# A change to a kernel

A Trainium2 kernel in raw Bass. Each change is traced through the code before it is run; then its result is given, and at the end why.

## The inputs

From the reference program:

~~~python
kernel_name = 'mk_decoder_postln_d1_seqx_r8_951b7f'
~~~

The reference program's inputs, by name, type and shape:

~~~text
x: float32 [32, 64, 256]
ctx_512: float32 [32, 64, 64]
L0_attn_Wq: float32 [256, 256]
L0_attn_Wk: float32 [256, 256]
L0_attn_Wv: float32 [256, 256]
L0_attn_Wg: float32 [256, 256]
L0_attn_Wp: float32 [256, 256]
L0_xattn_Wq: float32 [2048, 256]
L0_xattn_w_kc_q: float32 [16, 128, 192]
L0_xattn_w_kc_kv: float32 [16, 128, 64]
L0_xattn_W_qr: float32 [16, 192, 64]
L0_xattn_W_kr: float32 [16, 64, 64]
L0_xattn_Wo: float32 [256, 2048]
L0_ffn_gate_weight: float32 [32, 256]
L0_ffn_gate_up_proj: float32 [32, 192, 256]
L0_ffn_down_proj: float32 [32, 256, 96]
L0_ffn_layer_alpha: float32 []
~~~

## The kernel

This version passes the check below. Parts that the changes do not touch are left out, as marked.

~~~python
from contextlib import ExitStack
import numpy as np
import concourse.bass as bass
from concourse import mybir
F32 = mybir.dt.float32
F32R = mybir.dt.float32r
I32 = mybir.dt.int32
ALU = mybir.AluOpType
ACT = mybir.ActivationFunctionType
AX = mybir.AxisListType.X
P = 128
D = 256
KC = D // P
SEQ = 64
TOKENS = 32 * SEQ
TILES = 4
BT = TILES * P
BLOCKS = TOKENS // BT
SEQS = BT // SEQ
PAIRS = 8
QUADS = PAIRS // 2
SLOTS = 3 * QUADS
DC = 64
DQ = 192
HALF = DQ // 2
EXPERTS = 32
INTER = 96
TOPK = 8
TAU = 0.05
GROUP = 4
ROWS = GROUP * INTER // P
SHARE = INTER // ROWS
GROUPS = EXPERTS // GROUP
GW = GROUP * INTER
LN_EPS = 1e-5
RMS_EPS = float(np.finfo(np.float32).eps)
RSQRT_SEED = 1597463007.0
def build(nc, a, out, c_dram):
    ctx = ExitStack()
    sb = lambda stack, name, shape, dt=F32: stack.enter_context(nc.sbuf_tensor(name, shape, dt))
    sem = lambda name: ctx.enter_context(nc.semaphore(name))
    x2T_all = sb(ctx, "x2T_all", [P, KC, TOKENS])
    c_all = sb(ctx, "c_all", [P, BLOCKS * TILES, EXPERTS])
    ident = sb(ctx, "ident", [P, P])
# ... lines 45 to 63 left out
    u_w = sb(att, "u_w", [P, PAIRS, D])
    roped = sb(att, "roped", [P, 8, BT])
    kv = sb(att, "kv", [P, SEQS, DC])
    kt = sb(att, "kt", [P, SEQS, DC])
    bd = sb(att, "bd", [P, SEQS, P])
    bdT = sb(att, "bdT", [P, SEQS, P])
    prod = sb(att, "prod", [P, 4, BT])
    x1 = sb(att, "x1", [P, TILES, D])
    x2T = sb(att, "x2T", [P, KC, BT])
    gate_w = sb(att, "gate_w", [P, KC, EXPERTS])
    rev_index = sb(att, "rev_index", [P, EXPERTS])
# ... lines 75 to 79 left out
    rs = sb(att, "rs", [P, 8, TILES])
    prod2 = sb(att, "prod2", [P, 2, BT])
    ss = small[:, 0:4]
    nt = small[:, 12:24].rearrange("p (k t) -> p k t", t=4)
# ... lines 84 to 105 left out
    ffn = ExitStack()
    f_raw = sb(ffn, "f_raw", [P, 2, KC * 2 * GW + ROWS * D])
    f_hi = sb(ffn, "f_hi", [P, 2, KC * 2 * GW + ROWS * D], F32R)
    f_lo = sb(ffn, "f_lo", [P, 2, KC * 2 * GW + ROWS * D], F32R)
    cT = sb(ffn, "cT", [P, TOKENS])
    cb = sb(ffn, "cb", [P, 2, TOKENS])
    y_hi = sb(ffn, "y_hi", [P, KC, TOKENS], F32R)
    y_lo = sb(ffn, "y_lo", [P, KC, TOKENS], F32R)
    sg = sb(ffn, "sg", [P, 2, BT])
    su = sb(ffn, "su", [P, 2, BT])
    hc = sb(ffn, "hc", [P, 2, BT])
    h_hi = sb(ffn, "h_hi", [P, 3, BT], F32R)
    h_lo = sb(ffn, "h_lo", [P, 3, BT], F32R)
    res = sb(ffn, "res", [P, BLOCKS, TILES, D])
    fst = sb(ffn, "fst", [P, TILES, 6])
    fsm = sb(ffn, "fsm", [P, 32])
# ... lines 122 to 124 left out
    ffn.close()
    acc = x2T_all
    GU = KC * 2 * GW
    def gate_up(w, kc, gu, j):
        o = (kc * 2 + gu) * GW + j * P
        return w[:, o:o + P]
    def down(w, j, m):
        o = GU + j * D + m * P
        return w[:, o:o + P]
    ps = ctx.enter_context(nc.psum_tensor("ps", [P, 8, 512], F32))
    bank = lambda i: ps[:, i, :]
    KV_BANKS = (3, 5)
    FIRST_KV_BANKS = (4, 5)
    LOGITS = ps[:, 7, 0:TILES * EXPERTS]
    m_bank = lambda g, h: 4 + (g + h) % 2
    lq_bank = lambda b, g, j: 0 if g == QUADS - 1 and j == 1 and b < BLOCKS - 1 else 4 + 2 * j
    score_bank = lambda b: 2 if b < BLOCKS - 1 else 0
    turn_bank = lambda b: 2 - score_bank(b)
    made = lambda i: (prod[:, 0:2], prod[:, 2:4], prod2[:, 0:2])[i % 3]
    a_pair = lambda a, k: a[:, k % KC, k // KC // 2].rearrange("p (r h j c) -> p r h j c", h=2, j=2, c=32)[:, :, :, k // KC % 2]
    a_psum = lambda k: ps[:, k % 4, 0:384].rearrange("p (r h c) -> p r h c", h=2, c=32)
    LAST_LOGITS = ps[:, 4, 0:TILES * EXPERTS]
    s_ident, s_tables = sem("ident_loaded"), sem("tables_loaded")
# ... lines 148 to 180 left out
    s_own_v, s_kprod = sem("vector_own_steps"), sem("kv_products_ready")
# ... lines 182 to 187 left out
    s_g, s_up = sem("gate_in_psum"), sem("up_in_psum")
    s_sg, s_su, s_hc = sem("silu_ready"), sem("silu_up_ready"), sem("hidden_ready")
    s_hhi, s_hlo = sem("hidden_hi_ready"), sem("hidden_lo_ready")
    s_d, s_acc = sem("down_step_done"), sem("accumulated")
    s_res_end = sem("last_tiles_ready")
    s_ft, s_scale, s_res, s_out = sem("ffn_out_in_psum"), sem("final_scale_ready"), sem("result_ready"), sem("result_stored")
    class Own:
        def __init__(self, eng, s):
            self.eng, self.s, self.n = eng, s, 0
        def step(self, ins):
            ins.then_inc(self.s, 1)
            self.n += 1
            return self.n
        def need(self, n=None):
            self.eng.wait_ge(self.s, self.n if n is None else n)
        def restart(self):
            self.need()
            self.eng.sem_clear(self.s)
            self.n = 0
    def split_matmuls(pe, dst, l_hi, l_lo, r_hi, r_lo, first, last, check=False):
        pe.matmul(dst, l_hi, r_hi, start=first, stop=False, skip_group_check=check)
        pe.matmul(dst, l_hi, r_lo, start=False, stop=False, skip_group_check=check)
        return pe.matmul(dst, l_lo, r_hi, start=False, stop=last, skip_group_check=check)
    def rsqrt(dve, own, value, y, t, half):
        own.need()
        own.step(dve.tensor_scalar(y.bitcast(I32), value.bitcast(I32), -0.5, RSQRT_SEED, ALU.mult, ALU.add))
        for _ in range(3):
            own.need()
            own.step(dve.scalar_tensor_tensor(out=t, in0=y, scalar=half, in1=y, op0=ALU.mult, op1=ALU.mult))
            own.need()
            own.step(dve.scalar_tensor_tensor(out=y, in0=t, scalar=1.5, in1=y, op0=ALU.add, op1=ALU.mult))
# ... lines 219 to 233 left out
    STEPS = 2 * BLOCKS * ROWS
    NB = 2 * BLOCKS
    FIRST_ORDER = ((0, 0), (0, 1), (0, 2), (1, 0), (1, 1), (0, 3), (1, 2), (1, 3))
    LAST_ORDER = ((0, 0), (0, 1), (0, 2), (1, 0), (1, 1), (1, 2), (0, 3), (1, 3))
    def turn_of(nb, first, last=False):
        return FIRST_ORDER[nb] if first else LAST_ORDER[nb] if last else (nb // BLOCKS % 2, nb % BLOCKS)
    def place(k, first, last=False):
        return (*turn_of(k // ROWS, first, last), k % ROWS)
    cols = lambda n: slice(n * BT, (n + 1) * BT)
    def over_groups(eng, body):
        body(0, True, False)
        with eng.Fori(0, GROUPS // 2 - 2) as i:
            body(i + 1, False, False)
        body(GROUPS // 2 - 1, False, True)
    C_BANKS = (2, 3, 6, 4)
    def turn_c(pe, n):
        if n == LAST:
            pe.wait_ge(s_c, BLOCKS)
        else:
            pe.wait_ge(s_kept, 32 * LAST + 1)
        for t in range(TILES):
            src = rt[:, 3, t, :] if n == LAST else c_all[:, TILES * n + t, :]
            mm = pe.transpose(ps[0:EXPERTS, C_BANKS[n], t * P:(t + 1) * P], src, ident[:])
        mm.then_inc(s_ctp, 1)
    def cT_out(act, n):
        act.wait_ge(s_q, 24 * BLOCKS)
        act.wait_ge(s_ctp, n + 1)
        act.activation(cT[0:EXPERTS, cols(n)], ps[0:EXPERTS, C_BANKS[n], :], ACT.Copy).then_inc(s_cT, 1)
    def y_hi_out(act, n):
        src = x2T[:] if n == LAST else x2T_all[:, :, cols(n)]
        if n == LAST:
            act.wait_ge(s_x2T, 4 * BLOCKS)
        else:
            act.wait_ge(s_q, 24 * BLOCKS)
            act.wait_ge(s_kept, 32 * LAST + 1)
        act.activation(y_hi[:, :, cols(n)], src, ACT.Copy).then_inc(s_yhi, 1)
    def y_lo_out(pool, n):
        src = x2T[:] if n == LAST else x2T_all[:, :, cols(n)]
        pool.wait_ge(s_yhi, n + 1)
        for m in range(KC):
            ins = pool.tensor_tensor(y_lo[:, m, cols(n)], src[:, m], y_hi[:, m, cols(n)].bitcast(F32), ALU.subtract)
        ins.then_inc(s_ylo, 1)
    def f_hi_out(act, w, part):
        s = slice(part * 768, (part + 1) * 768)
        act.activation(f_hi[:, w, s], f_raw[:, w, s], ACT.Copy).then_inc(s_fhi, 1)
    F_PARTS = 6
    f_hi_step = lambda w, first, last: (20 if first else 14) if w == 0 else 2 if last else 4
    f_lo_step = lambda w, last: 15 if w == 0 else 3 if last else 5
    def f_lo_part(eng, w, g, part):
        eng.wait_ge(s_fhi, g * 3 + part // 2 + 1)
        s = slice(part * 384, (part + 1) * 384)
        ins = eng.tensor_tensor(f_lo[:, w, s], f_raw[:, w, s], f_hi[:, w, s].bitcast(F32), ALU.subtract)
        if part == F_PARTS - 1:
            ins.then_inc(s_flo, 1)
    def h_lo_out(eng, done, k, used=True):
        eng.wait_ge(s_hhi, done + 1)
        if used:
            eng.wait_ge(s_d, done - 2)
        if eng is nc.gpsimd and k == POOL_STEPS[0]:
            eng.wait_ge(s_hlo, done)
        eng.tensor_tensor(h_lo[:, k % 3], hc[:, k % 2], h_hi[:, k % 3].bitcast(F32), ALU.subtract).then_inc(s_hlo, 1)
    X2_STEPS, LOGITS_STEP, ROUTE_STEPS, TURN_C = (2, 4), 5, (8, 8, 9, 9, 10, 10), 11
    NORM2_STEP = 1
    FINAL_BANKS = (4, 4, 4, 0)
    POOL_STEPS = range(14, 22)
    TURN_OUT_STEPS, STATS_STEPS, SCALE_STEPS, APPLY_STEPS = (15, 18, 21), (15, 18, 22), (16, 19, 23), (17, 20)
    def final_sum(n):
        f = FINAL_BANKS[n]
        return ps[:, f:f + 2, :].rearrange("p k (t d) -> p (k t) d", d=D)
    def ffn_scalar(act, x2T_out):
        def body(it, first, last):
            base = it * STEPS
            def hi(k):
                act.wait_ge(s_hc, base + k + 1)
                if not first or k >= 3:
                    act.wait_ge(s_d, base + k - 2)
                act.activation(h_hi[:, k % 3], hc[:, k % 2], ACT.Copy).then_inc(s_hhi, 1)
            for k in range(STEPS):
                act.wait_ge(s_g, base + k + 1)
                if not first or k >= 2:
                    act.wait_ge(s_su, base + k - 1)
                act.activation(sg[:, k % 2], bank(2 * (k % 2)), ACT.Silu).then_inc(s_sg, 1)
                if not first or k >= 1:
                    hi(k - 1)
                if first and k in X2_STEPS:
                    for i in range(2):
                        x2T_out(LAST, 2 * X2_STEPS.index(k) + i, 4 + i)
# ... lines 321 to 328 left out
                if 0 <= part < 3:
                    if part == 0:
                        act.wait_ge(s_fload[1], it * 32 + 32)
                    f_hi_out(act, 1, part)
                part = k - f_hi_step(0, first, last)
                if 0 <= part < 3 and not last:
                    if part == 0:
                        act.wait_ge(s_fload[0], it * 32 + 64)
                        act.wait_ge(s_d, base + (6 if first else 4) * ROWS)
                    f_hi_out(act, 0, part)
                if last and k in APPLY_STEPS:
                    final_apply(APPLY_STEPS.index(k))
            if last:
                hi(STEPS - 1)
                final_apply(2)
                final_apply(3)
        def final_apply(n):
            y = final_sum(n)
            act.wait_ge(s_scale, n + 1)
            for t in range(2 if n == LAST else TILES):
                act.activation(res[:, n, t], y[:, t], ACT.Identity, bias=fscale[:, n, 1, t:t + 1],
                               scale=fscale[:, n, 0, t:t + 1]).then_inc(s_res, 1)
        over_groups(act, body)
    def ffn_pool(pool):
        for part in range(F_PARTS):
            f_lo_part(pool, 1, 1, part)
        y_lo_out(pool, LAST)
        for part in range(F_PARTS):
            f_lo_part(pool, 0, 2, part)
        for k in POOL_STEPS:
            h_lo_out(pool, (GROUPS // 2 - 1) * STEPS + k, k)
    def ffn_sync(sp, keep_x2):
        def load(w, g):
            sp.dma_start(f_raw[:, w, 0:GU], a["L0_ffn_gate_up_proj"][g]).then_inc(s_fload[w], 16)
            sp.dma_start(f_raw[:, w, GU:], a["L0_ffn_down_proj"][g]).then_inc(s_fload[w], 16)
        def load_c(w, g, n):
            rows = c_dram[g, :, cols(n)].unsqueeze(1).broadcast_to((GROUP, SHARE, BT))
            sp.dma_start(cb[:, w, cols(n)], rows).then_inc(s_cb[w][n], 16)
        def store_c(n):
            sp.wait_ge(s_cT, n + 1)
            sp.dma_start(c_dram.rearrange("g e t -> (g e) t")[:, cols(n)], cT[0:EXPERTS, cols(n)]).then_inc(s_cdram, 16)
            sp.wait_ge(s_cdram, 16 * n + 16)
            load_c(0, 0, n)
            load_c(1, 1, n)
        sp.wait_ge(s_qr, SLOTS * BLOCKS)
        sp.wait_ge(s_q, 24 * BLOCKS)
        sp.wait_ge(s_kept, 32 * LAST + 1)
        load(0, 0)
        for n in range(LAST):
            store_c(n)
        sp.wait_ge(s_sub, 8 * LAST + 4)
        load(1, 1)
        keep_x2(LAST)
        store_c(LAST)
        with sp.Fori(0, GROUPS // 2 - 1) as it:
            for w in range(2):
                sp.wait_ge(s_flo, 2 * it + w + 1)
                load(w, 2 * it + w + 2)
            for w in range(2):
                for n in range(BLOCKS):
                    sp.wait_ge(s_hc, it * STEPS + ROWS * max(BLOCKS * w + n + 1, FIRST_ORDER.index((w, n)) + 1))
                    load_c(w, 2 * it + w + 2, n)
        for n in range(BLOCKS):
            if n == LAST:
                sp.wait_ge(s_res_end, 2)
                sp.dma_start(out[n, :, 2:4], res[:, n, 2:4]).then_inc(s_out, 16)
                sp.wait_ge(s_res, TILES * n + 2)
                sp.dma_start(out[n, :, 0:2], res[:, n, 0:2]).then_inc(s_out, 16)
            else:
                sp.wait_ge(s_res, TILES * (n + 1))
                sp.dma_start(out[n], res[:, n]).then_inc(s_out, 16)
        sp.wait_ge(s_out, 16 * (BLOCKS + 1))
    def ffn_vector(dve, own, residual2, norm2, shift_logits, route):
        dve.sem_inc(s_acc, 1)
        def final_norm(n, part):
            y = final_sum(n)
            own.need()
            if part == 0:
                for t in range(TILES):
                    dve.wait_ge(s_ft, n + 1 + (n == LAST and t >= 2))
                    own.step(dve.bn_stats(fst[:, t, :], y[:, t]))
            else:
                for t in range(TILES):
                    own.step(dve.bn_aggr(fmv[:, t, :], fst[:, t, :]))
                own.need()
                own.step(dve.tensor_scalar(fnt[:, 0], fmv[:, :, 1], LN_EPS, None, ALU.add))
                own.step(dve.tensor_scalar(fnt[:, 1], fmv[:, :, 1], LN_EPS, -0.5, ALU.add, ALU.mult))
                rsqrt4(dve, own, fnt[:, 0], fscale[:, n, 0], fnt[:, 2], fnt[:, 3], fnt[:, 1])
                own.need()
                dve.scalar_tensor_tensor(out=fscale[:, n, 1], in0=fmv[:, :, 0], scalar=-1.0, in1=fscale[:, n, 0],
                                         op0=ALU.mult, op1=ALU.mult).then_inc(s_scale, 1)
                dve.wait_ge(s_scale, n + 1)
        def body(it, first, last):
            base = it * STEPS
            def lo(k):
                h_lo_out(dve, base + k, k, not first or k >= 3)
            def accumulate(nb):
                w, n = turn_of(nb, first, last)
                if first and w == 0 and n == LAST:
                    dve.wait_ge(s_kept, 32 * LAST + 17)
                dve.wait_ge(s_d, base + ROWS * (nb + 1))
                dve.wait_ge(s_acc, it * NB + nb + 1)
                halves = 2 if last and nb == NB - 1 else 1
                for i in range(halves):
                    s = slice(i * BT // halves, (i + 1) * BT // halves)
                    a = acc[:, :, n * BT + s.start:n * BT + s.stop]
                    dve.tensor_tensor(a, a, ps[:, 6:8, s], ALU.add).then_inc(s_acc, 1)
            for k in range(STEPS):
                w, n, j = place(k, first, last)
                dve.wait_ge(s_sg, base + k + 1)
                dve.wait_ge(s_up, base + k + 1)
                dve.tensor_tensor(su[:, k % 2], sg[:, k % 2], bank(2 * (k % 2) + 1), ALU.mult).then_inc(s_su, 1)
                if j == 0:
                    dve.wait_ge(s_cb[w][n], it * 16 + 16)
                if last and k - 2 in POOL_STEPS:
                    dve.wait_ge(s_hlo, base + k - 1)
                dve.wait_ge(s_su, base + k + 1)
                dve.tensor_tensor(hc[:, k % 2], su[:, k % 2], cb[:, w, cols(n)], ALU.mult).then_inc(s_hc, 1)
                if (k - 4) % ROWS == 0 and (not first or k >= 4):
                    accumulate((k - 4) // ROWS)
                if last and k == POOL_STEPS[-1] + 2:
                    dve.wait_ge(s_hlo, base + k - 1)
                if (not first or k >= 1) and not (last and k - 1 in POOL_STEPS):
                    lo(k - 1)
                for w, g in ((1, 2 * it + 1), (0, 2 * it + 2)):
                    part = k - f_lo_step(w, last)
                    if 0 <= part < F_PARTS and not first and not (last and w == 0):
                        f_lo_part(dve, w, g, part)
                if first and k == 0:
                    residual2(LAST, 3, 6)
                if first and k in (NORM2_STEP, NORM2_STEP + 1):
                    norm2(LAST, 2 + k - NORM2_STEP)
                if first and k == LOGITS_STEP + 1:
                    shift_logits(LAST, LAST_LOGITS)
                for part in range(6):
                    if first and k == ROUTE_STEPS[part]:
                        route(LAST, part)
                if last and k in STATS_STEPS:
                    final_norm(STATS_STEPS.index(k), 0)
                if last and k in SCALE_STEPS[0:2]:
                    final_norm(SCALE_STEPS.index(k), 1)
            if last:
                lo(STEPS - 1)
                final_norm(2, 1)
                accumulate(NB - 1)
                final_norm(3, 0)
                final_norm(3, 1)
                y = final_sum(LAST)
                for t in (2, 3):
                    dve.tensor_scalar(res[:, LAST, t], y[:, t], fmv[:, t, 0:1], fscale[:, LAST, 0, t:t + 1],
                                      ALU.subtract, ALU.mult).then_inc(s_res_end, 1)
        over_groups(dve, body)
    def ffn_up(pe, it, k, first, last=False):
        base = it * STEPS
        w, n, j = place(k, first, last)
        f = 2 * (k % 2)
        if j == 0 and n == 0:
            pe.wait_ge(s_fhi, 3 * (2 * it + w) + 3)
            pe.wait_ge(s_flo, 2 * it + w + 1)
        if first and j == 0 and w == 0:
            pe.wait_ge(s_ylo, n + 1)
        if first and k == 0:
            pe.wait_ge(s_sub, 8 * BLOCKS)
        if first and k == 1:
            pe.wait_ge(s_at, 4 * BLOCKS)
        if not first or k >= 2:
            pe.wait_ge(s_su, base + k - 1)
        for gu, s in ((0, s_g), (1, s_up)):
            for kc in range(KC):
                mm = split_matmuls(pe, bank(f + gu), gate_up(f_hi[:, w], kc, gu, j), gate_up(f_lo[:, w], kc, gu, j),
                                   y_hi[:, kc, cols(n)], y_lo[:, kc, cols(n)], kc == 0, kc == KC - 1)
            mm.then_inc(s, 1)
    def ffn_tensor(pe, turn_x2, logits):
        def body(it, first, last):
            base = it * STEPS
            def dn(k):
                w, n, j = place(k, first, last)
                pe.wait_ge(s_hlo, base + k + 1)
                if first and k == 0:
                    pe.wait_ge(s_r2, 4 * BLOCKS)
                if j == 0:
                    pe.wait_ge(s_acc, it * NB + k // ROWS + 1)
                for m in range(KC):
                    mm = split_matmuls(pe, bank(6 + m), down(f_hi[:, w], j, m), down(f_lo[:, w], j, m),
                                       h_hi[:, k % 3], h_lo[:, k % 3], j == 0, j == ROWS - 1)
                mm.then_inc(s_d, 1)
            def turn_out(n):
                pe.wait_ge(s_acc, it * NB + LAST_ORDER.index((1, n)) + 2)
                if n in (1, 2):
                    pe.wait_ge(s_res, TILES * n)
                if n == LAST:
                    pe.wait_ge(s_su, base + STEPS - 1)
                f = FINAL_BANKS[n]
                for t in range(TILES):
                    if n == LAST and t == 2:
                        pe.wait_ge(s_acc, it * NB + NB + 2)
                    for m in range(KC):
                        c = n * BT + t * P
                        mm = pe.transpose(ps[:, f + t // 2, (t % 2) * D + m * P:(t % 2) * D + (m + 1) * P],
                                          acc[:, m, c:c + P], ident[:])
                    if t == TILES - 1 or n == LAST and t == 1:
                        mm.then_inc(s_ft, 1)
            for k in range(STEPS):
                if not first or k >= 2:
                    ffn_up(pe, it, k, first, last)
                    dn(k - 2)
                if first and k in X2_STEPS:
                    pe.wait_ge(s_ct, 8 * BLOCKS)
                    pe.wait_ge(s_x2T, 4 * LAST + 2 * X2_STEPS.index(k))
                    for i in range(2):
                        turn_x2(LAST, 2 * X2_STEPS.index(k) + i, 4 + i)
                if first and k == LOGITS_STEP:
                    logits(LAST, LAST_LOGITS)
                if first and k == TURN_C:
                    turn_c(pe, LAST)
                if last and k in TURN_OUT_STEPS:
                    turn_out(TURN_OUT_STEPS.index(k))
            if last:
                dn(STEPS - 2)
                dn(STEPS - 1)
                turn_out(3)
        over_groups(pe, body)
    block = ctx.enter_context(nc.Block())
    LAST = BLOCKS - 1
    def over_blocks(linear, pairs, cross):
        linear(0)
        pairs(0, False, True)
        for b in range(LAST):
            cross(b, True)
            pairs(b + 1, True, b + 1 < LAST)
        cross(LAST, False)
    @block.sync
    def _(sp):
        def load_x(b):
            sp.dma_start(xb[:], a["x"][b]).then_inc(s_xb, 16)
        def load_kv(b):
            for h in range(2):
                sp.dma_start(kv[64 * h:64 * h + 64, :, :], a["ctx_512"][b]).then_inc(s_kv, 16)
        load_x(0)
        sp.dma_start(ident[:], a["ident"]).then_inc(s_ident, 16)
        for i, name in enumerate(("L0_attn_Wq", "L0_attn_Wk", "L0_attn_Wv", "L0_attn_Wg")):
            sp.dma_start(raw_w[i], a[name]).then_inc(s_raw0[i], 16)
# ... lines 571 to 584 left out
        def keep_x2(b):
            sp.wait_ge(s_x2T, 4 * b + 4)
            sp.dma_start(x2T_all[:, :, bass.ts(b, BT)], x2T[:]).then_inc(s_kept, 16)
        def keep_c(b):
            sp.wait_ge(s_c, b + 1)
            sp.dma_start(c_all[:, bass.ts(b, TILES), :], rt[:, 3, :, :]).then_inc(s_kept, 16)
        def next_kv(b):
            sp.wait_ge(s_bd, 2 * b + 2)
            load_kv(b + 1)
        def next_x(b):
            sp.wait_ge(s_r1, 2 * b + 2)
            load_x(b + 1)
# ... lines 597 to 607 left out
    def _(pool):
# ... lines 609 to 612 left out
        def rope_kv(b):
            pool.wait_ge(s_kv, 32 * b + 32)
            for lo, src in ((0, 32), (32, 0)):
                sink = ropek[:, 1, lo:lo + 32].unsqueeze(1).broadcast_to((P, SEQS, 32))
                pool.tensor_tensor(kt[:, :, lo:lo + 32], kv[:, :, src:src + 32], sink, ALU.mult).then_inc(s_kprod, 1)
            pool.wait_ge(s_kprod, 3 * b + 2)
            pool.tensor_tensor(kv[:], kv[:], cosk, ALU.mult).then_inc(s_kprod, 1)
        def sum_kv(b):
            pool.wait_ge(s_kprod, 3 * b + 3)
            pool.tensor_tensor(kt[:], kv[:], kt[:], ALU.add).then_inc(s_kvr, 1)
        def diagonal(b):
            pool.wait_ge(s_kprod, 3 * b + 3)
            for h in range(2):
                r = slice(64 * h, 64 * h + 64)
                if h:
                    pool.wait_ge(s_bd, 2 * b + 1)
                pool.tensor_tensor(bd[r, :, 64 * h:64 * h + 64], kv[r], kt[r], ALU.add).then_inc(s_bd, 1)
            pool.wait_ge(s_bd, 2 * b + 2)
        def linear(b):
            rope_kv(b)
            diagonal(b)
        def pairs(b, later, following):
            if later:
                pool.wait_ge(s_uo, 4 * b)
            for t in range(SLOTS):
                for k in range(2):
                    pool.wait_ge(s_rp, 24 * b + 2 * t + k + 1)
                    if t >= 4 and k == 0:
                        pool.wait_ge(s_qr, SLOTS * b + t - 3)
                    pool.tensor_tensor(roped[:, 2 * (t % 4) + k], made(2 * t + k)[:, 0], made(2 * t + k)[:, 1], ALU.add)\
                        .then_inc(s_rope, 1)
        def cross(b, following):
            if following:
                if b:
                    pool.wait_ge(s_c, b)
                rope_kv(b + 1)
                pool.wait_ge(s_nrm, 8 * b + 2)
                sum_kv(b + 1)
            else:
                for n in range(LAST):
                    y_lo_out(pool, n)
                    for part in range(F_PARTS if n == 0 else 0):
                        f_lo_part(pool, 0, 0, part)
        over_blocks(linear, pairs, cross)
        ffn_pool(pool)
    @block.scalar
    def _(act):
        def squares(b):
            act.wait_ge(s_xb, 16 * b + 16)
            for t in range(TILES):
                act.activation(xn[:, t], xb[:, t], ACT.Square, accum_out=ss[:, t:t + 1]).then_inc(s_ss, 1)
        def xT_hi_out(b, m, s_in, s_done):
            act.wait_ge(s_in, 2 * b + m + 1)
            act.activation(xT_hi[:, m], bank((6, 7)[m]), ACT.Copy).then_inc(s_done, 1)
        def tanh(b, i):
            act.wait_ge(s_pj, 8 * b + i + 1)
            act.activation(qkgv[:, (0, 1, 2, 3, 6, 7, 4, 5)[i]], bank(6 + i % 2), ACT.Tanh, scale=0.5).then_inc(s_th, 1)
        def x2T_out(b, t, f):
            act.wait_ge(s_x2t, 4 * b + t + 1)
            if t == 0:
                act.wait_ge(s_kept, 32 * b + 1)
            act.activation(x2T[:, :, t * P:(t + 1) * P],
                           ps[:, f, 0:KC * P].rearrange("p (c s) -> p c s", c=KC), ACT.Copy).then_inc(s_x2T, 1)
        def bdT_out(b, i):
            act.wait_ge(s_bdt, 2 * b + i + 1)
            f = KV_BANKS[i] if b else FIRST_KV_BANKS[i]
            act.activation(bdT[:, 4 * i:4 * i + 4, :].rearrange("p s n -> p (s n)"), bank(f), ACT.Copy)\
                .then_inc(s_bdT, 1)
        def a_hi_out(k):
            act.wait_ge(s_aps, k + 1)
            act.activation(a_pair(a_hi, k), a_psum(k), ACT.Copy).then_inc(s_ahi, 1)
        def linear(b):
            squares(b)
            def w_hi_out(i):
                act.wait_ge(s_raw0[i], 16)
                act.activation(w_hi[:, i], raw_w[i], ACT.Copy).then_inc(s_whi, 1)
# ... lines 689 to 695 left out
            for g in range(QUADS):
                act.wait_ge(s_mps, g + 1)
                act.activation(m_w[0:64, g, :], ps[0:64, m_bank(g, 0), 0:6 * DC], ACT.Copy).then_inc(s_m, 1)
                tanh(b, 2 + g)
            tanh(b, 6)
# ... lines 701 to 711 left out
        def lq_out(b, p):
            f = lq_bank(b, p // 2, p % 2)
            act.wait_ge(s_qr, SLOTS * b + 3 * (p // 2) + 3)
            act.activation(lq[:, p].rearrange("p (h n) -> p h n", h=2), ps[:, f:f + 2, 0:256], ACT.Copy)\
                .then_inc(s_lq, 1)
        def pairs(b, later, following):
# ... lines 718 to 728 left out
            for p in range(PAIRS - 2):
                lq_out(b, p)
            for m in range(2 if following else 0):
                xT_hi_out(b + 1, m, s_xt, s_xthi)
            lq_out(b, PAIRS - 2)
            lq_out(b, PAIRS - 1)
        def cross(b, following):
            n = b + 1
            def expo(t):
                for i in range(2):
                    w = e[:, t % 2, i * 512:(i + 1) * 512]
                    act.wait_ge(s_sub, 8 * b + 2 * t + i + 1)
                    act.activation(w, w, ACT.Exp).then_inc(s_exp, 1)
            def turned(t):
                act.wait_ge(s_tp, 4 * b + t + 1)
                act.activation(at[:, t % 2], ps[:, turn_bank(b):turn_bank(b) + 2, :].rearrange("p k (r s) -> p (k r) s", s=P), ACT.Copy)\
                    .then_inc(s_at, 1)
            def context(t):
                for h in range(2):
                    act.wait_ge(s_av, 8 * b + 2 * t + h + 1)
                    act.activation(ct[:, :, 64 * h:64 * h + 64], bank(4 + h).rearrange("p (r s) -> p r s", s=SEQ),
                                   ACT.Copy).then_inc(s_ct, 1)
            xout = lambda t: x2T_out(b, t, 5)
            def diagonal():
                act.wait_ge(s_kvr, n)
                act.wait_ge(s_seqfree, n)
                for h in range(2):
                    r = slice(64 * h, 64 * h + 64)
                    act.activation(bd[r, :, 64 * h:64 * h + 64], kt[r], ACT.Copy).then_inc(s_bd, 1)
            if following:
# ... lines 759 to 810 left out
    def _(dve):
# ... lines 812 to 832 left out
        def rms(b):
            dve.wait_ge(s_ss, 4 * b + 4)
            own.need()
            own.step(dve.tensor_scalar(nt[:, 0], ss, 1.0 / D, RMS_EPS, ALU.mult, ALU.add))
            own.step(dve.tensor_scalar(nt2[:, 0], ss, -0.5 / D, -0.5 * RMS_EPS, ALU.mult, ALU.add))
            rsqrt4(dve, own, nt[:, 0], nt[:, 1], nt[:, 2], nt2[:, 1], nt2[:, 0])
            own.need()
            for t in range(TILES):
                dve.tensor_scalar(xn[:, t], xb[:, t], nt[:, 1, t:t + 1], None, ALU.mult).then_inc(s_xn, 1)
        def xT_lo_out(b, m, s_in, s_done):
            dve.wait_ge(s_in, 2 * b + m + 1)
            dve.tensor_tensor(xT_lo[:, m], bank(6 + m), xT_hi[:, m].bitcast(F32), ALU.subtract).then_inc(s_done, 1)
        def silu(b, i):
            dve.wait_ge(s_th, 8 * b + i + 1)
            dst = qkgv[:, (0, 1, 2, 3, 6, 7)[i]]
            dve.scalar_tensor_tensor(out=dst, in0=dst, scalar=1.0, in1=bank(6 + i % 2), op0=ALU.add, op1=ALU.mult)\
                .then_inc(s_pa, 1)
        def masked(b):
            dve.wait_ge(s_st, b + 1)
            dve.tensor_tensor(st[:].rearrange("p (t n) -> p t n", n=P), bank(6).rearrange("p (t n) -> p t n", n=P),
                              mask[:].unsqueeze(1).broadcast_to((P, TILES, P)), ALU.mult).then_inc(s_sm, 1)
        def gated(b, m):
            dve.wait_ge(s_ot, 2 * b + m + 1)
            dve.scalar_tensor_tensor(out=gT[:, m], in0=gT[:, m], scalar=1.0, in1=bank((7, 6)[m]),
                                     op0=ALU.add, op1=ALU.mult).then_inc(s_og, 1)
        def residual1(b, i):
            dve.wait_ge(s_y, 2 * b + i + 1)
            dve.scalar_tensor_tensor(
                out=xn[:, 2 * i:2 * i + 2], in0=bank(7 - i).rearrange("p (t n) -> p t n", n=D), scalar=1.0 / 16,
                in1=xb[:, 2 * i:2 * i + 2], op0=ALU.mult, op1=ALU.add).then_inc(s_r1, 1)
        def norm1(b):
            dve.wait_ge(s_r1, 2 * b + 2)
            own.need()
            norm_rows(xn, 0, TILES, s_x1)
        def a_lo_out(k):
            dve.wait_ge(s_ahi, k + 1)
            dve.tensor_tensor(a_pair(a_lo, k), a_psum(k), a_pair(a_hi, k).bitcast(F32), ALU.subtract).then_inc(s_alo, 1)
# ... lines 870 to 872 left out
            def w_lo_out(i):
                dve.wait_ge(s_whi, i + 1)
                dve.tensor_tensor(w_lo[:, i], raw_w[i], w_hi[:, i].bitcast(F32), ALU.subtract).then_inc(s_wlo, 1)
# ... lines 876 to 910 left out
        def times(dst, src, table):
            return dve.tensor_tensor(
                t64(dst), t64(bank(src)), ropeq[:, table, :].unsqueeze(1).broadcast_to((P, SEQS, SEQ)), ALU.mult)
        def pairs(b, later, following):
            def side(t, i):
                if later and t == 2 and i == 3:
                    shift_logits(b - 1, LOGITS)
                if following and t == 4 and i == 3:
                    rms(b + 1)
                for place, part in ((7, 0), (10, 2)) if following else ((4, 0), (7, 2), (10, 4)):
                    if later and t == place and i == 3:
                        route(b - 1, part)
                        route(b - 1, part + 1)
# ... lines 924 to 936 left out
        def shift(b, t):
# ... lines 938 to 941 left out
            for i in range(2):
# ... lines 943 to 948 left out
                dve.tensor_tensor(heads(e[:, t % 2, i * 512:(i + 1) * 512]), sc, bc(m, SEQ), ALU.subtract)\
                    .then_inc(s_sub, 1)
        def normalise(b, t, halves=(0, 1)):
            for i in halves:
                dve.wait_ge(s_exp, 8 * b + 2 * t + i + 1)
                w = heads(e[:, t % 2, i * 512:(i + 1) * 512])
                own.need()
                own.step(dve.tensor_reduce(sm[:, 0, 8 * i:8 * i + 8], w, AX, ALU.add))
                own.need()
                own.step(dve.reciprocal(sm[:, 1, 8 * i:8 * i + 8], sm[:, 0, 8 * i:8 * i + 8]))
                own.need()
                dve.tensor_tensor(w, w, bc(sm[:, 1, 8 * i:8 * i + 8], SEQ), ALU.mult).then_inc(s_nrm, 1)
        def residual2(b, t, f):
            dve.wait_ge(s_uo, 4 * b + t + 1)
            if t == 0:
                dve.wait_ge(s_x1c, b + 1)
            dve.tensor_tensor(x1[:, t], ps[:, f, 0:D], x1[:, t], ALU.add).then_inc(s_r2, 1)
        def norm2(b, t):
            dve.wait_ge(s_r2, 4 * b + t + 1)
            own.need()
            norm_rows(x1, t, 1, s_x2)
# ... lines 970 to 993 left out
        row = lambda k: rs[:, k, :]
        rb = lambda k: bc(row(k), EXPERTS)
        def tt(o, x, y, op):
            own.need()
            own.step(dve.tensor_tensor(o, x, y, op))
        def red(o, x, op):
            own.need()
            own.step(dve.tensor_reduce(o, x, AX, op))
        def shift_logits(b, place):
            lg = place.rearrange("p (t x) -> p t x", x=EXPERTS)
            dve.wait_ge(s_lg, b + 1)
            red(row(0), lg, ALU.max)
            own.need()
            dve.tensor_tensor(r0, lg, rb(0), ALU.subtract).then_inc(s_lsub, 1)
        def route(b, part):
            if part == 0:
                dve.wait_ge(s_lexp, b + 1)
                red(row(1), r1, ALU.add)
                own.need()
                own.step(dve.reciprocal(row(2), row(1)))
                tt(r0, r1, rb(2), ALU.mult)
            elif part == 1:
                own.need()
                for t in range(TILES):
                    own.step(dve.max(top[:, t, :], r0[:, t]))
                own.need()
                for t in range(TILES):
                    own.step(dve.match_replace(r1[:, t], top[:, t, :], r0[:, t], -1.0))
                own.need()
                own.step(dve.scalar_tensor_tensor(out=r2, in0=r1, scalar=0.0, in1=r0, op0=ALU.is_lt, op1=ALU.mult))
            elif part == 2:
                red(row(0), r2, ALU.add)
                own.step(dve.tensor_tensor(row(3), top[:, :, 7], neg.broadcast_to((P, TILES)), ALU.mult))
                own.step(dve.tensor_scalar(rs[:, 4, 0:1], neg, -1.0, 1.0, ALU.mult, ALU.add))
                own.need()
                own.step(dve.tensor_scalar(row(1), row(0), 1e-12, None, ALU.max))
                own.step(dve.scalar_tensor_tensor(out=row(3), in0=top[:, :, 0], scalar=rs[:, 4, 0:1], in1=row(3),
                                                  op0=ALU.mult, op1=ALU.add))
                own.need()
                own.step(dve.reciprocal(row(2), row(1)))
                own.step(dve.tensor_tensor(r1, r0, rb(3), ALU.is_equal))
                own.need()
                own.step(dve.tensor_tensor(r2, r2, rb(2), ALU.mult))
            elif part == 3:
                own.need()
                own.step(dve.tensor_tensor(r1, r1, rev_index[:].unsqueeze(1).broadcast_to((P, TILES, EXPERTS)),
                                           ALU.mult))
                red(row(5), r1, ALU.max)
                own.step(dve.tensor_scalar(r0, r2, alpha[:, 0:1], None, ALU.mult))
                tt(r1, r1, rb(5), ALU.is_equal)
                tt(r1, r1, r2, ALU.mult)
            elif part == 4:
                red(row(6), r0, ALU.max)
                own.need()
                own.step(dve.tensor_scalar(row(7), row(6), TAU, None, ALU.is_lt))
                own.step(dve.scalar_tensor_tensor(out=r2, in0=r0, scalar=TAU, in1=r2, op0=ALU.is_ge, op1=ALU.mult))
                tt(r1, r1, rb(7), ALU.mult)
                tt(r2, r2, r1, ALU.add)
            else:
                red(row(0), r2, ALU.add)
                own.need()
                own.step(dve.tensor_scalar(row(1), row(0), 1e-12, None, ALU.max))
                own.need()
                own.step(dve.reciprocal(row(2), row(1)))
                own.need()
                dve.wait_ge(s_kept, 32 * b + 1)
                dve.tensor_tensor(r3, r2, rb(2), ALU.mult).then_inc(s_c, 1)
# ... lines 1061 to 1117 left out
    def _(pe):
        def turn_x(b, m, s_in, s_done):
            for t in range(TILES):
                pe.wait_ge(s_in, 4 * b + t + 1)
                mm = pe.transpose(ps[:, 6 + m, t * P:(t + 1) * P], xn[:, t, m * P:(m + 1) * P], ident[:])
            mm.then_inc(s_done, 1)
# ... lines 1124 to 1142 left out
        def self_scores(b):
            pe.wait_ge(s_th, 8 * b + 7)
            for t in range(TILES):
                s = slice(t * P, (t + 1) * P)
                for kc in range(KC):
                    mm = pe.matmul(ps[:, 6, s], kT[:, kc, s], qT[:, kc, s], start=kc == 0, stop=kc == KC - 1)
            mm.then_inc(s_st, 1)
        def self_context(b, m):
            if m == 0:
                pe.wait_ge(s_th, 8 * b + 8)
                pe.wait_ge(s_pa, 6 * b + 6)
                pe.wait_ge(s_sm, b + 1)
            for t in range(TILES):
                s = slice(t * P, (t + 1) * P)
                mm = pe.matmul(ps[:, 7 - m, s], v[:, t, m * P:(m + 1) * P], st[:, s], start=True, stop=True)
            mm.then_inc(s_ot, 1)
        def attn_out(b, i):
            pe.wait_ge(s_og, 2 * b + 2)
            for t in (2 * i, 2 * i + 1):
                for kc in range(KC):
                    mm = pe.matmul(ps[:, 7 - i, (t % 2) * D:(t % 2 + 1) * D], gT[:, kc, t * P:(t + 1) * P],
                                   wp[:, kc, :], start=kc == 0, stop=kc == KC - 1)
            mm.then_inc(s_y, 1)
        def turn_kv(b, i, f):
            pe.wait_ge(s_bd, 2 * b + 2)
            for q in range(4 * i, 4 * i + 4):
                mm = pe.transpose(ps[:, f, (q % 4) * P:(q % 4 + 1) * P], bd[:, q, :], ident[:])
            mm.then_inc(s_bdt, 1)
# ... lines 1171 to 1186 left out
        def fold_a(k0, k1):
            pe.wait_ge(s_raw1, 32)
            for k in range(k0, k1):
                p, kc = k // KC, k % KC
                if k >= 4:
                    pe.wait_ge(s_alo, k - 3)
                l = [raw_wq[:, 2 * p + h, kc * P:(kc + 1) * P] for h in range(2)]
                for h in range(2):
                    mm = pe.matmul(a_psum(k)[:, :, h], l[h], raw_kcq[:, 2 * p + h, :].rearrange("p (r c) -> p r c", c=32),
                                   start=True, stop=True)
                mm.then_inc(s_aps, 1)
# ... lines 1198 to 1210 left out
        def turn_x2(b, t, f):
            pe.wait_ge(s_x2, 4 * b + t + 1)
            for m in range(KC):
                mm = pe.transpose(ps[:, f, m * P:(m + 1) * P], x1[:, t, m * P:(m + 1) * P], ident[:])
            mm.then_inc(s_x2t, 1)
        def logits(b, place):
            pe.wait_ge(s_x2T, 4 * b + 4)
            for t in range(TILES):
                for kc in range(KC):
                    mm = pe.matmul(place[:, t * EXPERTS:(t + 1) * EXPERTS], x2T[:, kc, t * P:(t + 1) * P],
                                   gate_w[:, kc, :], start=kc == 0, stop=kc == KC - 1)
            mm.then_inc(s_lg, 1)
        def keep_warm(n, f=0):
            for _ in range(n):
                pe.matmul(ps[:, f, 0:2 * P], ones[:, 0:P], ones[:], start=True, stop=True)
# ... lines 1226 to 1334 left out
        def cross(b, following):
            n = b + 1
            def turn(t):
                for p in range(PAIRS):
                    if p % 4 == 0:
                        pe.wait_ge(s_nrm, 8 * b + 2 * t + p // 4 + 1)
                    mm = pe.transpose(ps[:, turn_bank(b) + p // 4, (p % 4) * P:(p % 4 + 1) * P], e[:, t % 2, p * P:(p + 1) * P],
                                      ident[:])
                mm.then_inc(s_tp, 1)
            def context(t):
# ... lines 1345 to 1349 left out
                for h in range(2):
# ... lines 1351 to 1354 left out
                    pe.matmul(bank(4 + h), bd[:, 2 * t + h, :], at[:, t % 2, :, 64 * h:64 * h + 64],
                              start=True, stop=True).then_inc(s_av, 1)
            def project(t):
                f = 4 if following else 6
                pe.wait_ge(s_ct, 8 * b + 2 * t + 2)
                if not following and t >= 1:
                    pe.wait_ge(s_r2, 4 * b + t)
                for c in range(PAIRS):
                    mm = pe.matmul(ps[:, f, 0:D], ct[:, c, :], u_w[:, (c + 4 * (t // 2)) % 8, :],
                                   start=c == 0, stop=c == PAIRS - 1)
                mm.then_inc(s_uo, 1)
            def xout(t):
                pe.wait_ge(s_ct, 8 * b + 6)
                if t >= 1:
                    pe.wait_ge(s_x2T, 4 * b + t)
                turn_x2(b, t, 5)
# ... lines 1371 to 1439 left out
def _constants():
# ... lines 1441 to 1444 left out
    def table(dim):
        inv = (f(1.0) / np.power(f(10000.0), np.arange(0, dim, 2, dtype=f) / f(dim))).astype(f)
        ang = np.repeat(np.arange(SEQ, dtype=f)[:, None] * inv[None, :], 2, axis=1)
        return np.sin(ang).astype(f), np.cos(ang).astype(f)
    sin, cos = table(DQ)
    rows = np.stack([np.tile(t, (1, 4)) for u in (np.arange(i, i + 32) for i in (0, 32, 64))
# ... lines 1451 to 1454 left out
    c["ropek"] = np.ascontiguousarray(np.tile(np.stack([cos, sin], axis=1), (2, 1, 1))).astype(f)
    c["rev_index"] = np.tile(np.arange(EXPERTS, 0, -1, dtype=f)[None], (P, 1))
    return c
def kernel(**inputs):
# ... lines 1459 to 1483 left out
    aps = {n: nc.dram_tensor("in_" + n, v.shape, mybir.dt.from_np(v.dtype), kind="ExternalInput").ap()
           for n, v in arrays.items()}
    out = nc.dram_tensor("out", (BLOCKS, P, TILES, D), F32, kind="ExternalOutput").ap()
    c_dram = nc.dram_tensor("routing", (GROUPS, GROUP, TOKENS), F32).ap()
# ... lines 1488 to 1491 left out
~~~

## The check

Each version is built for the chip and then run in the instruction-level simulator with its race detector on. The run must end, and the outputs must be finite and agree with the reference within bounds. A version can fail by a data race, a semaphore race, a deadlock, NaN or inf, wrong values, a read of memory that it has not written, or a refusal by the build. The simulator fills memory that was never written with NaN and refuses most reads of bytes that still belong to an earlier tile. The race detector takes semaphore waits and drains, with what follows from them, as order. Queue order serves between TensorE's matmuls and transposes, except in the row-tile case below; on another engine it does not order a compute instruction's write after an earlier compute instruction's read, whatever the distance. It also counts as data races, when nothing orders them, two engines on one PSUM bank and 32-partition quadrant, reads included; two matmuls from different row tiles of one tiling mode into one bank and quadrant; and two Pool instructions in which different Q7 cores both read or both write the same 16 partitions, the cores being counted from each operand's start partition. A wait on an engine's compute instruction covers its earlier compute instructions. Most reads of SBUF or PSUM bytes last written under another tensor's name are refused, padding included.

## Change 1, to the kernel above

~~~diff
--- before.py
+++ after.py
@@ -294,9 +294,10 @@
         eng.tensor_tensor(h_lo[:, k % 3], hc[:, k % 2], h_hi[:, k % 3].bitcast(F32), ALU.subtract).then_inc(s_hlo, 1)
     X2_STEPS, LOGITS_STEP, ROUTE_STEPS, TURN_C = (2, 4), 5, (8, 8, 9, 9, 10, 10), 11
     NORM2_STEP = 1
-    FINAL_BANKS = (4, 4, 4, 0)
+    FINAL_BANKS = (4, 4, 4, 6)
     POOL_STEPS = range(14, 22)
-    TURN_OUT_STEPS, STATS_STEPS, SCALE_STEPS, APPLY_STEPS = (15, 18, 21), (15, 18, 22), (16, 19, 23), (17, 20)
+    TURN_OUT_STEPS, STATS_STEPS, SCALE_STEPS, APPLY_STEPS = (15, 18, 21), (15, 18, 21), (16, 19, 22), (17, 20)
+    TOKEN_STEPS = range(6 * ROWS, 8 * ROWS)
     def final_sum(n):
         f = FINAL_BANKS[n]
         return ps[:, f:f + 2, :].rearrange("p k (t d) -> p (k t) d", d=D)
@@ -390,10 +391,10 @@
                     load_c(w, 2 * it + w + 2, n)
         for n in range(BLOCKS):
             if n == LAST:
-                sp.wait_ge(s_res_end, 2)
-                sp.dma_start(out[n, :, 2:4], res[:, n, 2:4]).then_inc(s_out, 16)
-                sp.wait_ge(s_res, TILES * n + 2)
-                sp.dma_start(out[n, :, 0:2], res[:, n, 0:2]).then_inc(s_out, 16)
+                for t in range(2):
+                    sp.wait_ge(s_res_end, t + 1)
+                    sp.wait_ge(s_res, TILES * n + t + 1)
+                    sp.dma_start(out[n, :, t:4:2], res[:, n, t:4:2]).then_inc(s_out, 16)
             else:
                 sp.wait_ge(s_res, TILES * (n + 1))
                 sp.dma_start(out[n], res[:, n]).then_inc(s_out, 16)
@@ -405,7 +406,7 @@
             own.need()
             if part == 0:
                 for t in range(TILES):
-                    dve.wait_ge(s_ft, n + 1 + (n == LAST and t >= 2))
+                    dve.wait_ge(s_ft, n + 1 + (t if n == LAST else 0))
                     own.step(dve.bn_stats(fst[:, t, :], y[:, t]))
             else:
                 for t in range(TILES):
@@ -428,11 +429,8 @@
                     dve.wait_ge(s_kept, 32 * LAST + 17)
                 dve.wait_ge(s_d, base + ROWS * (nb + 1))
                 dve.wait_ge(s_acc, it * NB + nb + 1)
-                halves = 2 if last and nb == NB - 1 else 1
-                for i in range(halves):
-                    s = slice(i * BT // halves, (i + 1) * BT // halves)
-                    a = acc[:, :, n * BT + s.start:n * BT + s.stop]
-                    dve.tensor_tensor(a, a, ps[:, 6:8, s], ALU.add).then_inc(s_acc, 1)
+                a = acc[:, :, cols(n)]
+                dve.tensor_tensor(a, a, ps[:, 6:8, :], ALU.add).then_inc(s_acc, 1)
             for k in range(STEPS):
                 w, n, j = place(k, first, last)
                 dve.wait_ge(s_sg, base + k + 1)
@@ -444,7 +442,7 @@
                     dve.wait_ge(s_hlo, base + k - 1)
                 dve.wait_ge(s_su, base + k + 1)
                 dve.tensor_tensor(hc[:, k % 2], su[:, k % 2], cb[:, w, cols(n)], ALU.mult).then_inc(s_hc, 1)
-                if (k - 4) % ROWS == 0 and (not first or k >= 4):
+                if (k - 4) % ROWS == 0 and (not first or k >= 4) and not (last and k - 4 in TOKEN_STEPS):
                     accumulate((k - 4) // ROWS)
                 if last and k == POOL_STEPS[-1] + 2:
                     dve.wait_ge(s_hlo, base + k - 1)
@@ -465,12 +463,10 @@
                         route(LAST, part)
                 if last and k in STATS_STEPS:
                     final_norm(STATS_STEPS.index(k), 0)
-                if last and k in SCALE_STEPS[0:2]:
+                if last and k in SCALE_STEPS:
                     final_norm(SCALE_STEPS.index(k), 1)
             if last:
                 lo(STEPS - 1)
-                final_norm(2, 1)
-                accumulate(NB - 1)
                 final_norm(3, 0)
                 final_norm(3, 1)
                 y = final_sum(LAST)
@@ -512,26 +508,56 @@
                     mm = split_matmuls(pe, bank(6 + m), down(f_hi[:, w], j, m), down(f_lo[:, w], j, m),
                                        h_hi[:, k % 3], h_lo[:, k % 3], j == 0, j == ROWS - 1)
                 mm.then_inc(s_d, 1)
+            def sum_turned():
+                pe.wait_ge(s_acc, it * NB + TOKEN_STEPS[0] // ROWS + 1)
+                for t in range(TILES):
+                    for m in range(KC):
+                        c = LAST * BT + t * P
+                        pe.matmul(final_sum(LAST)[:, t, m * P:(m + 1) * P], acc[:, m, c:c + P], ident[:],
+                                  start=t % 2 == 0 and m == 0, stop=False, is_transpose=True, skip_group_check=True)
+            def dn_tokens(k):
+                w, n, j = place(k, first, last)
+                end = k == STEPS - 1
+                row = slice(GU + j * D, GU + (j + 1) * D)
+                def high(t):
+                    h = h_hi[:, k % 3, t * P:(t + 1) * P]
+                    for f in (f_hi, f_lo):
+                        pe.matmul(final_sum(LAST)[:, t], h, f[:, w, row], start=False, stop=False, skip_group_check=True)
+                def low(t):
+                    return pe.matmul(final_sum(LAST)[:, t], h_lo[:, k % 3, t * P:(t + 1) * P], f_hi[:, w, row],
+                                     start=False, stop=end, skip_group_check=True)
+                pe.wait_ge(s_hhi, base + k + 1)
+                for t in range(2 if end else TILES):
+                    high(t)
+                pe.wait_ge(s_hlo, base + k + 1)
+                for t in range(TILES):
+                    if end and t >= 2:
+                        high(t)
+                    mm = low(t)
+                    if end:
+                        mm.then_inc(s_ft, 1)
+                if not end:
+                    mm.then_inc(s_d, 1)
             def turn_out(n):
                 pe.wait_ge(s_acc, it * NB + LAST_ORDER.index((1, n)) + 2)
                 if n in (1, 2):
                     pe.wait_ge(s_res, TILES * n)
-                if n == LAST:
-                    pe.wait_ge(s_su, base + STEPS - 1)
                 f = FINAL_BANKS[n]
                 for t in range(TILES):
-                    if n == LAST and t == 2:
-                        pe.wait_ge(s_acc, it * NB + NB + 2)
                     for m in range(KC):
                         c = n * BT + t * P
                         mm = pe.transpose(ps[:, f + t // 2, (t % 2) * D + m * P:(t % 2) * D + (m + 1) * P],
                                           acc[:, m, c:c + P], ident[:])
-                    if t == TILES - 1 or n == LAST and t == 1:
-                        mm.then_inc(s_ft, 1)
+                mm.then_inc(s_ft, 1)
             for k in range(STEPS):
                 if not first or k >= 2:
                     ffn_up(pe, it, k, first, last)
-                    dn(k - 2)
+                    if last and k - 2 == TOKEN_STEPS[0]:
+                        sum_turned()
+                    if last and k - 2 in TOKEN_STEPS:
+                        dn_tokens(k - 2)
+                    else:
+                        dn(k - 2)
                 if first and k in X2_STEPS:
                     pe.wait_ge(s_ct, 8 * BLOCKS)
                     pe.wait_ge(s_x2T, 4 * LAST + 2 * X2_STEPS.index(k))
@@ -544,9 +570,8 @@
                 if last and k in TURN_OUT_STEPS:
                     turn_out(TURN_OUT_STEPS.index(k))
             if last:
-                dn(STEPS - 2)
-                dn(STEPS - 1)
-                turn_out(3)
+                dn_tokens(STEPS - 2)
+                dn_tokens(STEPS - 1)
         over_groups(pe, body)
     block = ctx.enter_context(nc.Block())
     LAST = BLOCKS - 1
~~~

### Trace

1. The diff in order.
- `FINAL_BANKS[3]` moves from 0 to 6. STATS/SCALE steps for tile group 2 become 21 and 22. `TOKEN_STEPS = range(18, 24)` is new, since ROWS = 3.
- Sync: the last block is stored as strided halves `t:4:2`, waiting on `s_res_end` and `s_res`.
- `final_norm`: the wait on `s_ft` for n = 3 becomes 4 + t.
- `accumulate`: the halving goes, and calls for k-4 in 18..23 are skipped.
- Vector: `final_norm(2, 1)` moves into step 22, and `accumulate(NB - 1)` goes from the tail.
- PE: `sum_turned` and `dn_tokens` are new, on banks 6 and 7, with `s_hhi`, `s_hlo`, `s_d` and `s_ft`. `turn_out` loses its LAST branches, and with them the waits on `s_su` and on `s_acc` NB + 2.
- PE loop and tail: dn(18..23) become `dn_tokens`, and `turn_out(3)` goes.

2. Constants: KC = 2, BT = 512, BLOCKS = 4, STEPS = 24, NB = 8, LAST = 3. In `LAST_ORDER`, nb 6 = (0,3) and nb 7 = (1,3), so steps 18..23 all belong to block 3. The skipped accumulates are those of k = 22 (nb 6) and the old tail (nb 7). At k = 1, k-4 = -3 is not in `TOKEN_STEPS`, so nb = -1 still runs and adds the earlier group's (1,3). Block 3 in `acc` is therefore complete apart from the two final groups.

3. Can `sum_turned` hang or start too soon? It waits `s_acc >= it * NB + 7`. `dve.sem_inc(s_acc, 1)` gives 1, and accumulate(nb) leaves it*8 + nb + 2, so nb 5 leaves it*8 + 7. That accumulate runs at DVE k = 19 and needs `s_d` base+18, from dn(17) at PE k = 19. PE reaches `sum_turned` at k = 20. The wait is met, and it also orders the DVE read of banks 6 and 7 before PE overwrites them.

4. Do the written-bits give the right sum? `final_sum(3)` places t = 0, 1 in the two halves of bank 6 and t = 2, 3 in bank 7. `start=t % 2 == 0 and m == 0` is true once per bank, at (0,0) and (2,0). By the Trainium skill's PSUM page, that clears the bits of the whole bank on the written quadrants. The other transposes find clear bits, overwrite and set them (fp32 transposes do set bits). The later matmuls with `start=False` add onto the turned sum.

5. Are the product shapes right? `h_hi[:, k % 3, t*P:(t+1)*P]` is [128 inter, 128 tokens], and `f[:, w, row]` is [128 inter, 256]. The output is [128 tokens, 256], matching `final_sum(LAST)[:, t]`. Both operands are F32R, and 256 columns stay within half a bank. The terms are h_hi·f_hi, h_hi·f_lo and h_lo·f_hi, the same three as before. `f_hi` and `f_lo` for w = 0 and w = 1 are ready by the `ffn_up` waits at k = 0 and k = 9, and nothing rewrites them in the last group.

6. Are the `s_d` counts still enough? `dn_tokens` increments it for k = 18..22, reaching base+23. The greatest remaining demand is hi(23) and lo(23) at base+21. The missing increment at k = 23 has no waiter. For `s_hlo`, Pool supplies steps 14..21. DVE waits base+22 at k = 23 before lo(22), so the increments stay in order.

7. Does moving the work for n = 2 hang? `turn_out(2)` at PE k = 21 waits `s_acc` it*8 + 7 (met at DVE k = 19) and `s_res` 8. The latter comes from `final_apply(1)` at ACT k = 20, which needs `s_scale` 2 from DVE k = 19. DVE k = 21 then waits `s_ft` 3 after its hc(21). PE's dn_tokens(19) needs h_lo of step 19, which Pool makes from hi(19) at ACT k = 20. There is no cycle.

8. The last PE step is k = 23, where `end` is true. The order is: wait `s_hhi` base+24; high(0), high(1); wait `s_hlo` base+24; low(0) +s_ft = 4; low(1) +s_ft = 5; high(2), low(2) = 6; high(3), low(3) = 7. The counts match DVE's `dve.wait_ge(s_ft, n + 1 + (t if n == LAST else 0))`, which wants 4, 5, 6, 7. No deadlock arises here.

9. What can run once `s_ft` is 4? DVE leaves its wait for t = 0 and issues `dve.bn_stats(fst[:, t, :], y[:, t])`, reading ps[:, 6, 0:256]. PE issues low(1) directly behind low(0), writing ps[:, 6, 256:512]. Nothing makes low(1) wait for the DVE read, and DVE's t = 0 wait covers PE only up to low(0). Are disjoint halves of the bank enough? The PSUM page says a TensorE write and a VectorE read on one bank and quadrant collide even at disjoint columns. Both accesses span all 128 partitions. The check counts this as a data race.

10. The same happens in bank 7: low(2) raises `s_ft` to 6 and DVE reads tile 2, while high(3) and low(3) write the other half. The removed code raised `s_ft` only at t = 1 and t = 3, once per bank, so no reader entered a bank while PE still had writes for it. Does any other edge order them? DVE's preceding work is lo(23), which PE's low(0) already needs. That edge runs from DVE to PE before the reads and orders nothing after them.

11. Tail stores: t = 0 stores tiles 0 and 2 after `s_res_end` 1 and `s_res` 13. t = 1 stores tiles 1 and 3 after 2 and 14. `s_out` totals 5·16, as awaited. ACT reads bank 6 (t = 0, 1) while DVE reads bank 7 (t = 2, 3), both after `s_scale` 4. That part is clean.

12. Weighing: sums, shapes, written-bits and counts all hold. The unordered pair is DVE `bn_stats` on tile 0 against PE's low(1), both in bank 6, with a second pair in bank 7. It exists on every schedule. The forecast is a data race of the PSUM bank kind.

Verdict before the run: it fails with a data race (chance of passing: 5 in 100).

### Result

The version failed with a data race.

~~~text
PsumBankConflict: PSUM bank conflict (core 0): DVE READ(ps) and the earlier PE WRITE(ps) both use PSUM bank 6, partitions 0-31, and nothing orders them: the earlier instruction is PE instruction #4613 and engine DVE is only synchronized with PE instructions through #4612.
Prior Instruction I-9448 :  PE Matmult out=[dt.float32@ps_set+3328:[[4096, 128], [1, 256]]] in=[dt.float32r@f_hi_set+4352:[[4608, 128], [1, 256]], dt.float32r@h_lo_set+1152:[[1536, 128], [1, 128]]] start_tensor_calc=False stop_tensor_calc=True tile_size=(128, 128) tile_position=(0, 0)  update:S[ffn_out_in_psum]++1
Current Instruction I-4426 : DVE BNStats wait:S[ffn_out_in_psum]>=4 out=[dt.float32@fst_set:[[24, 128], [1, 6]]] in=[dt.float32@ps_set+3072:[[4096, 128], [1, 256]]]  update:S[vector_own_steps]++1
~~~

## Trying a fix

Step 9 found this: PE instruction #4613 is low(1), writing bank 6 at offset 3328, while the wait for `s_ft` >= 4 covers only #4612, low(0). Step 10 gives bank 7's pair. `bn_stats` must wait for each bank's last write, at counts 5 and 7.

~~~diff
--- before.py
+++ after.py
@@ -407,5 +407,5 @@
             if part == 0:
                 for t in range(TILES):
-                    dve.wait_ge(s_ft, n + 1 + (t if n == LAST else 0))
+                    dve.wait_ge(s_ft, n + 1 + (t | 1 if n == LAST else 0))
                     own.step(dve.bn_stats(fst[:, t, :], y[:, t]))
             else:
~~~

For n = 3 the waits become 5, 5, 7, 7. Count 5 comes from low(1), after which PE writes only bank 7; count 7 comes from low(3), its last write. All four increments need nothing from these reads, so no cycle arises. ACT then reads bank 6 while DVE reads bank 7. The remaining risk is a fault hidden behind the first, mainly wrong sums from mixing transposes with accumulation. Chance of passing: 90 in 100.

The patched version passed the check.

The run confirms that waits of 5, 5, 7, 7 order each `bn_stats` after PE's last write to its bank, and that the token-major sums agree within bounds; the patched version was not run on a chip. The patch cures the fault in both banks. It gives up only the racing overlap with low(1), high(3) and low(3). The increments to 4 and 6 remain, but no wait names those counts any more.

## Why change 1 failed

The deciding rule is that two engines may not use one bank and quadrant unordered, even at disjoint columns. The check counts it by bank and quadrant, whatever the columns, and the Trainium skill's PSUM page names disjoint columns. Before the change, `s_ft` rose for the last block only after the second tile of each bank, so `bn_stats` entered a bank that PE had finished with.

A chip would be exposed too: the page reports `PSUM_COLLISION`, status 1004 and mostly wrong read data when such accesses overlap. Not run on a chip.

The trace in hindsight. The forecast before the first run was right, and step 9 decided it. Recounted: the `s_ft` values 4 to 7, `s_acc` it*8 + 7, `s_d` base+23 against a need of base+21, and five output stores all hold. Step 10's bank 7 pair was not reported, because the run stopped at bank 6; the patched version orders it as well, since tiles 2 and 3 wait for 7. Its pass settles for the check the doubts of steps 3 to 7 and 11: the turned sum with `start` once per bank, the `s_acc`, `s_d` and `s_hlo` counts, and the strided stores. The increments of step 8 are kept and reach 7 as counted there; only the counts that DVE waits for have changed.

To carry over. When a completion signal is moved from once per PSUM bank to once per tile and two tiles share a bank, check whether the producer still has writes to that bank after the signal that admits the reader. Disjoint columns do not separate the accesses of two engines in one bank and quadrant, reads included.
